# A change to a kernel

A Trainium2 kernel in raw Bass. Each change is traced through the code before it is run; then its result is given, and at the end why.

## The inputs

The reference program's inputs, by name, type and shape:

~~~text
L0_attn_x: float32 [4, 512, 128]
L0_attn_W_q: float32 [128, 128]
L0_attn_b_q: float32 [128]
L0_attn_W_k: float32 [128, 128]
L0_attn_b_k: float32 [128]
L0_attn_W_v: float32 [128, 128]
L0_attn_b_v: float32 [128]
L0_attn_W_o: float32 [128, 128]
L0_attn_b_o: float32 [128]
L0_ffn_ln1_g: float32 [128]
L0_ffn_ln1_b: float32 [128]
L0_ffn_ln2_g: float32 [128]
L0_ffn_ln2_b: float32 [128]
L0_ffn_wq: float32 [128, 128]
L0_ffn_bq: float32 [128]
L0_ffn_wk: float32 [128, 128]
L0_ffn_bk: float32 [128]
L0_ffn_wv: float32 [128, 128]
L0_ffn_bv: float32 [128]
L0_ffn_wo: float32 [128, 128]
L0_ffn_bo: float32 [128]
L0_ffn_gate_w: float32 [128, 8]
L0_ffn_gate_b: float32 [8]
L0_ffn_w1: float32 [8, 128, 512]
L0_ffn_b1: float32 [8, 512]
L0_ffn_w2: float32 [8, 512, 128]
L0_ffn_b2: float32 [8, 128]
L1_attn_w_in: float32 [384, 128]
L1_attn_b_in: float32 [384]
L1_attn_w_out: float32 [128, 128]
L1_attn_b_out: float32 [128]
L1_ffn_wi_w: float32 [512, 128]
L1_ffn_wo_w: float32 [128, 512]
L1_ffn_lora_As: float32 [8, 16, 128]
L1_ffn_lora_Bs: float32 [8, 512, 16]
L1_ffn_top_k_indices: int32 [2]
L1_ffn_top_k_values: float32 [2]
~~~

## The kernel

This version passes the check below. Parts that the changes do not touch are left out, as marked.

~~~python
from contextlib import ExitStack
import concourse.bass as bass
from concourse import mybir
F32 = mybir.dt.float32
BF16 = mybir.dt.bfloat16
I32 = mybir.dt.int32
U32 = mybir.dt.uint32
ALU = mybir.AluOpType
ACT = mybir.ActivationFunctionType
AX = mybir.AxisListType.X
P = 128
NB, S = 4, 512
TB = S // P
H, DH = 16, 8
HALF = P // 2
E, F = 8, 512
FB = F // P
TOPK = 2
RANK = 16
EPS = 1e-5
SCALE = float(1.0 / DH ** 0.5)
# ... lines 22 to 29 left out
NQK = 3
VW = DH + DH + 2
VROW = H * VW + 32 - VW
TILES = 2 * TB
SLOTS = TILES + E - 1
ROW = P + 1
# ... lines 36 to 43 stand in the diff
    True: [[(i, i * P, i * P, (i + 1) * P) for i in range(TB)],
# ... lines 45 to 60 left out
NEVER = 3e38
# ... lines 62 to 69 stand in the diff
NEXT = [("stats", 0, 0.0), ("rstd", 0, 0.0), ("norm", 0, 0.35), ("hT", 0, 0.5), ("q", 0, 0.65), ("qrem", 0, 0.7),
        ("k", 0, 0.8), ("krem", 0, 0.85), ("qmid", 0, 0.9), ("kmid", 0, 1.0), ("qlo", 0, 1.0), ("klo", 0, 1.05),
# ... lines 72 to 74 left out
STACK = [(0, 0), (0, 1), (0, 2), (1, 0), (1, 3), (1, 5), (0, 3), (0, 4), (1, 1), (1, 4), (0, 5), (1, 2)]
# ... lines 76 to 82 stand in the diff
ROUTE_ALONE = [("pick", 1.1), ("rank", 1.4), ("place", 1.45), ("place", 1.65), ("place", 1.85)], 1.7, 0.005
TILE = 0.207
UNIT = 0.26
def tiles_of(hm, at):
    jobs = []
    for t in range(SLOTS):
        up = at + TILE * t
# ... lines 90 to 104 left out
def segment(batches, causal_of, jobs):
# ... lines 106 to 130 left out
        to = min(end + LEAD, len(quads))
# ... lines 132 to 153 left out
    at = len(quads)
    while due or jobs:
# ... lines 156 to 158 left out
        slot += 1
# ... lines 160 to 172 stand in the diff
        for b in range(NB):
            jobs += norms(4 * m + b, end - 10.9 + 4 * b, BESIDE if b < NB - 1 else ALONE)
        jobs += routing(2 * m, end - 6.9, ROUTE_BESIDE) + routing(2 * m + 1, end + 1.1, ROUTE_ALONE)
        jobs += [(end - 0.8, "xload", 2 * m, None), (end + 4.0, "xload", 2 * m + 1, None)]
        jobs += tiles_of(2 * m, end + 0.75) + tiles_of(2 * m + 1, end + 4.5)
        jobs += [(end + 4.05, "yload", 4 * m + b, None) for b in range(2)] + \
            [(end + 7.75, "yload", 4 * m + b, None) for b in (2, 3)]
        jobs += [(end + 4.45, "yadd", 4 * m, None), (end + 4.55, "yadd", 4 * m + 1, None)]
        if m == 0:
            jobs += beginning(4, end + 4.6)
        else:
            jobs += [(end + 8.1, "yadd", 6, None), (end + 8.15, "yadd", 7, None)]
            for b, at in enumerate((4.5, 5.4, 8.1, 9.25)):
                jobs += norms(8 + b, end + at - 0.05, ALONE)
                jobs += dense(8 + b, end + 7.75 + 4 * UNIT * b)
            jobs += beginning(12, end + 9.0)
        plan += segment(batches, causal_of, jobs)
    end, jobs = 16, []
    for b, at in enumerate((5.5, 9.5, 14.9, 17.5)):
        jobs += norms(12 + b, at, BESIDE if b < NB - 1 else ALONE)
        jobs += dense(12 + b, (14.2, 15.4, 16.9, 18.4)[b])
        jobs += [((14.2, 15.4, 16.9, 18.4)[b] + 5 * UNIT, "send", b, None)]
    return plan + segment([12, 13, 14, 15], causal_of, jobs)
def program(nc, d):
    with ExitStack() as ctx:
        def sb(name, shape, dt=F32):
            return ctx.enter_context(nc.sbuf_tensor(name, shape, dt))
        def sem(name):
            return ctx.enter_context(nc.semaphore(name))
# ... lines 202 to 207 left out
        res = sb("res", [P, NRES, TB, ROW])
# ... lines 209 to 213 left out
        hTa = sb("hTa", [P, 2, S])
        minus_half = sb("minus_half", [P, TB])
        hT = sb("hT", [P, S])
# ... lines 217 to 234 left out
        on = sb("on", [P, TB, P])
        onT = sb("onT", [P, S])
        upd = sb("upd", [P, TB, P])
        upd2 = onT[:, :].rearrange("p (i c) -> p i c", i=TB)
        stage = sb("stage", [P, 6 * S])
        identf = sb("identf", [P, P])
        identb = sb("identb", [P, P], BF16)
        mask_q = sb("mask_q", [P, 2, 2, P], BF16)
        mask_k = sb("mask_k", [P, 2, 2, P], BF16)
# ... lines 244 to 260 stand in the diff
        pref = sb("pref", [P, TILES, E])
        score = sb("score", [P, TILES, E])
# ... lines 263 to 270 left out
        more = sb("more", [P, E, TILES])
        ntile = sb("ntile", [P, E])
        first = sb("first", [P, E])
# ... lines 274 to 281 left out
        pad_number = sb("pad_number", [P, SLOTS], U32)
# ... lines 283 to 289 stand in the diff
        YALL_AT = XS_AT + SLOTS * ROW
# ... lines 291 to 295 left out
        mid_e = stage[:, 4 * S:6 * S].rearrange("p (a b c) -> p a b c", a=2, c=P)
# ... lines 297 to 312 stand in the diff
        const_first = sem("const_first")
        const_done = sem("const_done")
# ... lines 315 to 322 stand in the diff
        x_folded = sem("x_folded")
# ... lines 324 to 328 left out
        a_full = sem("a_full")
        a_free = sem("a_free")
        b_full = sem("b_full")
        b_free = sem("b_free")
# ... lines 333 to 355 left out
        y_loaded = [sem(f"y_loaded{b}") for b in range(NB)]
# ... lines 357 to 415 stand in the diff
                at_a[ev] = ordinal["a"]
# ... lines 417 to 438 left out
        def need(eng, s, n):
            key = (eng.engine, s.name)
            if n > known.get(key, 0):
                eng.wait_ge(s, n)
                known[key] = n
        block = ctx.enter_context(nc.Block())
        def pair_of(k):
            return ps[:, 2 * (k % 2):2 * (k % 2) + 2, :]
        def a_tiles(k):
            return ps[:, 2 * (k % 2), :].rearrange("p (i c) -> p i c", c=P)
        def b_bank(o):
            return ps[:, first_b + o % nbanks_b, :]
        def b_tiles(o):
            return b_bank(o).rearrange("p (i c) -> p i c", c=P)
# ... lines 453 to 464 left out
        def need_x(eng, l):
            if 8 <= l < 12:
                need(eng, x_moe, 4 + l % NB + 1)
            else:
# ... lines 469 to 474 stand in the diff
            return divmod(number_of(hm, t) - back, SLOTS) if number_of(hm, t) >= back else None
        def last_batch(hm):
# ... lines 477 to 495 left out
        def pe_program(pe):
            for ev in plan:
                name, n, at = ev
                w = batch[n]["w"] if name in ATTENTION else None
                if name in A_JOBS:
                    ka = at_a[ev]
# ... lines 502 to 505 left out
                if name == "hT":
                    need(pe, at_norm, n + 1)
                    for i in range(TB):
                        ins = pe.transpose(b_tiles(o)[:, i, :], lnx[:, i, :], identf[:, :])
# ... lines 510 to 519 stand in the diff
                elif name == "p1":
# ... lines 521 to 572 left out
                elif name == "out":
                    need(pe, b_free, at_b[("onT", n, None)] + 1)
                    for i in range(TB):
                        ins = pe.matmul(a_tiles(ka)[:, i, :], onT[:, i * P:(i + 1) * P], w["wo"], start=True, stop=True)
                    ins.then_inc(a_full, 1)
                elif name == "lT":
                    pe.wait_ge(ln_norm, n + 1)
                    for i in range(TB):
                        ins = pe.transpose(b_tiles(o)[:, i, :], rows_of(n)[:, i, :], identf[:, :])
# ... lines 582 to 590 stand in the diff
                    pe.wait_ge(picked, n + 1)
# ... lines 592 to 616 left out
                elif name in ("fu0", "fu1"):
                    kx = int(name[2])
                    need(pe, a_free, at_a[("flip", FLIPS - 1, None)] + 1)
                    need(pe, b_free, at_b[("lT", n, None)] + 1)
                    pe.matmul(pair_of(ka)[:, 0, :] if kx else b_bank(o), wk[:, kx, at * P:(at + 1) * P], hTa[:, n % 2, :],
                              start=True, stop=True).then_inc(a_full if kx else b_full, 1)
                elif name == "fdn":
                    for k_ in range(FB):
                        pe.wait_ge(mid_done, FB * (n - 8) + k_ + 1)
                        for i in range(TB):
# ... lines 627 to 654 stand in the diff
                if name in ATTENTION:
                    N = batch[n]
                    w = N["w"]
                if name in B_JOBS:
                    o = at_b[ev]
                    need(a, b_full, o + 1)
# ... lines 661 to 673 stand in the diff
                                 scale=scale).then_inc(b_free, 1)
                elif name in ("qmid", "kmid"):
                    c_ = 0 if name == "qmid" else 1
                    need(a, rem_done[c_], n + 1)
                    a.activation(parts[:, c_, 1, :], q32[:, c_, :], ACT.Copy).then_inc(mid_cast[c_], 1)
# ... lines 679 to 681 left out
                elif name == "p2":
# ... lines 683 to 688 left out
                    for s in range(2):
                        need(a, b_full, o + s + 1)
                        a.activation(pt[:, k_ % NPT, S * s:S * s + width], b_bank(o + s)[:, 0:width],
                                     ACT.Exp).then_inc(b_free, 1)
                elif name == "evac":
                    need(a, pv_done, at_pv[final_pv(n, 2 * at + 1)] + 1)
                    if at_evac[(n, at)]:
# ... lines 696 to 702 stand in the diff
                        need(a, a_full, at_a[("out", n - 1, None)] + 1)
                        need(a, guard_done, 2 * N["guards"])
                    a.activation(onT[:, :], b_bank(o), ACT.Copy).then_inc(b_free, 1)
                elif name == "lT":
# ... lines 707 to 713 stand in the diff
                        a.activation(hTa[:, n % 2, :], b_bank(o), ACT.Copy).then_inc(b_free, 1)
                elif name == "tt":
                    if tile_before(n, at, 2):
                        need(a, b_full, at_b[("up", *tile_before(n, at, 2))] + 1)
                    a.activation(hTm[:, number_of(n, at) % 2, :], b_bank(o)[:, 0:P], ACT.Identity, bias=gcol[:, 3:4],
                                 scale=gcol[:, 2:3]).then_inc(b_free, 1)
                elif name == "up":
# ... lines 721 to 726 left out
                    ins.then_inc(b_free, 1)
                elif name == "fu0":
                    need(a, a_free, at_a[("dn", 2, SLOTS - 1)] + 1)
                    need(a, mid_done, FB * (n - 8) + at - 1)
                    a.activation(relu[:, at % 2, :], b_bank(o), ACT.Relu).then_inc(b_free, 1)
                elif name == "pads":
# ... lines 733 to 745 stand in the diff
            return eng.memset(va[i][:, :, :], 0.0)
        def one_value(eng, i, odd):
            pairs = va[i][:, :, 0:VW * H].rearrange("p k (o s c) -> p k o s c", o=2, c=VW)
            return eng.memset(pairs[:, :, odd, :, DH + 9 * odd:DH + 9 * odd + 1], 1.0)
# ... lines 750 to 753 left out
        def dve_program(v):
# ... lines 755 to 765 left out
            for ev in plan:
                name, n, at = ev
                if name in ATTENTION:
                    N = batch[n]
                    w = N["w"]
                if name in A_JOBS:
                    ka = at_a[ev]
                    need(v, a_full, ka + 1)
                if name == "stats":
# ... lines 775 to 788 left out
                        v.bn_stats(a_stats[:, j, :], tile(x, N["b"], j)).then_inc(at_stat, 1)
# ... lines 790 to 795 stand in the diff
                        need(v, b_full, at_b[("hT", n - 1, None)] + 1)
                    r_ = a_rstd2[:, :] if w["moe"] else a_rstd[:, n % NB, :]
                    for j in range(TB):
# ... lines 799 to 810 stand in the diff
                    zeros_between(v, 1).then_inc(cleared, 1)
                    ones_below(v, 1).then_inc(cleared, 1)
                elif name == "v":
# ... lines 814 to 819 stand in the diff
                        half = VW * H // 2
                        dst = va[n % 2][:, :, half * odd:half * (odd + 1)].rearrange("p k (s c) -> p k s c", c=VW)
                        for u in range(2):
# ... lines 823 to 830 stand in the diff
                    g, c_, t = at
                    need(v, m_parts, 4 * (at_quad[(n, g)] - 1))
                    if w["causal"]:
                        width = max(col + k1 - k0 for _, col, k0, k1 in PASS1[True][c_])
                        v.tensor_reduce(blockm[:, g % 2, :, t, PLACES[c_]],
                                        pair_of(ka)[:, :, 0:width].rearrange("p s (b c) -> p s b c", c=P), AX, ALU.max,
                                        negate=True).then_inc(a_free, 1)
# ... lines 838 to 845 left out
                elif name == "o":
# ... lines 847 to 853 left out
                    for odd in range(2):
                        g = 2 * at + odd
                        ins = v.tensor_tensor(on[:, :, 32 * g:32 * g + 32].rearrange("p i (j e) -> p i j e", e=DH),
# ... lines 857 to 859 left out
                                              .broadcast_to([P, TB, 4, DH]), ALU.mult)
                    ins.then_inc(a_free, 1)
# ... lines 862 to 868 stand in the diff
                        v.tensor_scalar(upd2[:, :, :], upd[:, :, :], 0.0, None, ALU.max).then_inc(guard_done, 1)
                        v.wait_ge(guard_done, 2 * N["guards"] + 1)
                        v.scalar_tensor_tensor(upd[:, :, :], upd[:, :, :], 0.0, upd2[:, :, :], ALU.min,
                                               ALU.add).then_inc(guard_done, 1)
# ... lines 873 to 886 left out
                elif name == "lnorm":
# ... lines 888 to 892 left out
                    src = res[:, n % NRES, :, 0:P] if n < 8 else tiles(x, n % NB)
                    for j in range(TB):
                        ins = v.tensor_scalar(rows_of(n)[:, j, :], src[:, j, :], l_mv[:, n % 2, j, 0:1],
# ... lines 896 to 905 stand in the diff
                    need(v, const_done, NCONST)
# ... lines 907 to 937 left out
                elif name == "place":
                    need(v, placed, n + 1)
                    step(v.tensor_tensor(last_e[:, :], first[:, :], ntile[:, :], ALU.add))
                    v.tensor_tensor(owner_c[:, :, :], count[0:1, :].rearrange("p (t o) -> p t o", o=1)
                                    .broadcast_to([1, SLOTS, E - 1]),
                                    last_e[0:1, 0:E - 1].rearrange("p (o e) -> p o e", o=1)
                                    .broadcast_to([1, SLOTS, E - 1]), ALU.is_ge).then_inc(owner_step, 1)
                    v.wait_ge(owner_step, 3 * n + 1)
                    v.tensor_reduce(ownerf[:, :], owner_c[:, :, :], AX, ALU.add).then_inc(owner_step, 1)
                    v.wait_ge(owner_step, 3 * n + 2)
                    v.tensor_copy(owner[:, SLOTS * (n % 2):SLOTS * (n % 2 + 1)], ownerf[:, :]).then_inc(owner_step, 1)
# ... lines 949 to 955 stand in the diff
                    v.tensor_copy(we[:, number_of(n, at) % NWE, :], experts[:, bass.ds(next_expert[n], 1), :]
# ... lines 957 to 971 left out
                elif name == "fu1":
# ... lines 973 to 976 left out
                    v.tensor_scalar(mid[:, at, :], pair_of(ka)[:, 0, :], 0.0, tkv[:, 1:2], ALU.max,
                                    ALU.mult).then_inc(a_free, 1)
                    need(v, a_free, ka + 1)
                    need(v, b_free, at_b[("fu0", n, at)] + 1)
                    v.scalar_tensor_tensor(mid[:, at, :], relu[:, at % 2, :], tkv[:, 0:1], mid[:, at, :], ALU.mult,
                                           ALU.add).then_inc(mid_done, 1)
                elif name == "fdn":
# ... lines 984 to 1003 stand in the diff
# ... lines 1004 to 1062 left out
        def pool_program(g_):
            for ev in plan:
                name, n, at = ev
                if name in ATTENTION:
                    N = batch[n]
                    w = N["w"]
                if name == "rstd":
# ... lines 1070 to 1077 left out
                    if w["moe"]:
# ... lines 1079 to 1083 left out
                        g_.tensor_scalar(a_tmp[:, :], a_tmp[:, :], EPS, None, ALU.add).then_inc(at_rstd, 1)
# ... lines 1085 to 1087 left out
                        g_.tensor_tensor(a_rstd2[:, :], a_tmp[:, :], r_, ALU.mult).then_inc(at_rstd, 1)
                elif name == "keep":
# ... lines 1090 to 1096 stand in the diff
                            g_.tensor_scalar(res[:, i % NRES, j, 0:P], tile(x, N["b"], j), a_mv[:, n % NB, j, 0:1],
                                             a_rstd[:, n % NB, j:j + 1], ALU.subtract, ALU.mult).then_inc(h_kept, 1)
# ... lines 1099 to 1105 left out
                elif name == "split":
# ... lines 1107 to 1113 left out
                    src = negm[:, at % 2].rearrange("p s t i -> p s (t i)")
# ... lines 1115 to 1122 left out
                elif name == "out":
# ... lines 1124 to 1129 left out
                    dst = res[:, N["moes"] % NRES, :, 0:P] if w["moe"] else tiles(x, N["b"])
# ... lines 1131 to 1138 left out
                elif name == "scatter":
# ... lines 1140 to 1144 left out
                    g_.indirect_dma_start(d["sorted"][n], bass.IndirectOffsetOnAxis(pos[:, n % 2, at:at + 1], 0),
                                          res[:, i % NRES, at % TB, :], None).then_inc(rows_sorted[i % NB], 16)
                elif name == "ysend":
                    r = number_of(n, at) % NY
                    g_.wait_ge(a_free, at_a[("dn", n, at)] + 1)
                    g_.indirect_dma_start(d["y_rows"][n], bass.IndirectOffsetOnAxis(numbers_y[:, r:r + 1], 0),
                                          ysb[:, r, :], None).then_inc(y_sent[r], 16)
        def sync_program(sp):
# ... lines 1153 to 1162 stand in the diff
                    for s in range(2):
# ... lines 1164 to 1187 stand in the diff
                    elif n == 2:
# ... lines 1189 to 1191 left out
                    for b in (0, 1):
                        sp.wait_ge(rows_sorted[2 * (n % 2) + b], 16 * TB * (n // 2 + 1))
# ... lines 1194 to 1196 left out
                elif name == "yload":
                    hm, b = n // 2, n % NB
# ... lines 1199 to 1206 left out
        def stack(eng, n, at):
# ... lines 1208 to 1219 left out
            dst, src = (qs, ks)[c_][n % NQK], parts[:, c_, part, :]
            if p_ < NPROD - 1:
                eng.dma_start(dst[p_:P:DH, :, :], src).then_inc(qk_loaded, 16)
                return
            for s in range(2):
                eng.dma_start(dst[HALF * s + p_:HALF * s + p_ + DH * (DH - 1):DH, :, :],
                              src[HALF * s:HALF * (s + 1) - DH]).then_inc(qk_loaded, 16)
# ... lines 1227 to 1248 stand in the diff
            sp.wait_ge(m_loaded, len(at_m) * 32)
        @block.gpsimd
        def _(g_):
# ... lines 1252 to 1269 left out
        @block.vector
# ... lines 1271 to 1306 stand in the diff
    d["out"] = nc.dram_tensor("out_dram", shape, F32, kind="ExternalOutput").ap()
    program(nc, d)
    return run_bass_kernel_spmd(nc, [arrays], core_ids=[0]).results[0]["out_dram"]
~~~

## The check

Each version is built for the chip and then run in the instruction-level simulator with its race detector on. The run must end, and the outputs must be finite and agree with the reference within bounds. A version can fail by a data race, a semaphore race, a deadlock, NaN or inf, wrong values, a read of memory that it has not written, or a refusal by the build. The simulator fills memory that was never written with NaN and refuses most reads of bytes that still belong to an earlier tile. The race detector takes semaphore waits and drains, with what follows from them, as order. Queue order serves between TensorE's matmuls and transposes, except in the row-tile case below; on another engine it does not order a compute instruction's write after an earlier compute instruction's read, whatever the distance. It also counts as data races, when nothing orders them, two engines on one PSUM bank and 32-partition quadrant, reads included; two matmuls from different row tiles of one tiling mode into one bank and quadrant; and two Pool instructions in which different Q7 cores both read or both write the same 16 partitions, the cores being counted from each operand's start partition. A wait on an engine's compute instruction covers its earlier compute instructions. Most reads of SBUF or PSUM bytes last written under another tensor's name are refused, padding included.

## Change 1, to the kernel above

~~~diff
--- before.py
+++ after.py
@@ -36,8 +36,11 @@
 NRES = 3
 NWE = 3
 NY = 8
-FLIPS = 2 + 2 * TOPK
+FLIPS = TOPK
 WE = 2 * F + FB + P
+C_FIRST = 2 * P + 6 + 4
+C_NEXT = C_FIRST + 4 * P + 2 * E + TOPK
+C_ALL = C_NEXT + 12 * P
 TWO_ONES = 1.0019378662109375
 PASS1 = {
     False: [[(i, 0, 0, S)] for i in range(TB)],
@@ -62,8 +65,10 @@
 LEAD = 2.0
 PREP = [("stats", 7.6), ("rstd", 7.55), ("norm", 7.1), ("hT", 6.9), ("q", 6.7), ("qrem", 6.65), ("k", 6.5),
         ("krem", 6.45), ("qmid", 6.3), ("kmid", 6.1), ("qlo", 6.05), ("klo", 5.9), ("v", 3.0), ("keep", -3.0)]
-HEAD = [("stats", 0), ("rstd", 0), ("norm", 0), ("hT", 0), ("q", 0), ("qrem", 0), ("k", 0), ("krem", 0), ("qmid", 0),
-        ("kmid", 0), ("qlo", 0), ("klo", 0), ("clear", 0), ("v", 0), ("stats", 1), ("rstd", 1), ("norm", 1)]
+HEAD = [("stats", 0), ("rstd", 0), ("norm", 0), ("stats", 1), ("rstd", 1), ("clear", 0), ("hT", 0), ("q", 0), ("qrem", 0),
+        ("k", 0), ("krem", 0), ("qmid", 0), ("kmid", 0), ("qlo", 0), ("klo", 0), ("v", 0), ("norm", 1)]
+HEAD_STACK = [(0, 0), (0, 1), (0, 2), (1, 0), (1, 3), (1, 5), (0, 3), (0, 4), (1, 1), (1, 4), (0, 5), (1, 2)]
+ON_ACT = [(1, 5), (1, 1), (1, 4), (1, 2)]
 SECOND = [("hT", 1.4), ("q", 1.3), ("qrem", 1.25), ("k", 1.15), ("krem", 1.1), ("qmid", 1.0), ("kmid", 0.9), ("qlo", 0.85),
           ("klo", 0.8), ("v", -1.0), ("keep", -7.0)]
 SECOND_STACK, SECOND_EVERY = 1.2, 0.2
@@ -76,7 +81,7 @@
 STACK_FROM, STACK_EVERY = 6.4, 0.25
 M_LATER = 4
 V_LATER = 2
-LOADS_FIRST, LOADS_FROM, LOADS_EVERY = 8, 3.1, 0.25
+LOADS_FROM, LOADS_EVERY = 3.1, 0.5
 BESIDE = [("lstats", 0.35), ("lrstd", 0.35), ("xfold", 0.55), ("lnorm", 0.8), ("lT", 1.3), ("gate", 1.7)]
 ALONE = [("lstats", 0.15), ("lrstd", 0.15), ("xfold", 0.25), ("lnorm", 0.55), ("lT", 0.8), ("gate", 1.05)]
 ROUTE_BESIDE = [("pick", 2.0), ("rank", 2.5), ("place", 2.7), ("place", 2.9), ("place", 3.1)], 3.2, 0.15
@@ -160,13 +165,12 @@
         at += 1 / 8
     assert done1 == len(pass1)
     return out
-def schedule(causal_of, loads):
-    first = [(-100.0, name, k, None) for name, k in HEAD] + [(-50.0, "stack", 0, which) for which in STACK]
+def schedule(causal_of):
+    first = [(-100.0, name, k, None) for name, k in HEAD] + [(-50.0, "stack", 0, which) for which in HEAD_STACK]
     first += [(at, "setup", i, None) for i, at in enumerate(SETUPS)]
-    first += [(-200.0 if i < LOADS_FIRST else LOADS_FROM + (i - LOADS_FIRST) * LOADS_EVERY, "load", i, None)
-              for i in range(loads)]
-    first += [(-0.9, "wflip", 0, None), (2.9, "gates", 0, None), *[(4.0 + hm, "pads", hm, None) for hm in range(4)], (8.0, "late", 0, None), (8.6, "late", 1, None)]
-    first += [(14.2 + 0.15 * f, "flip", f, None) for f in range(FLIPS)] + [(15.2, "perm", 0, None)]
+    first += [(LOADS_FROM + e * LOADS_EVERY, "load", e, None) for e in range(E)]
+    first += [*[(4.0 + hm, "pads", hm, None) for hm in range(4)], (8.0, "late", 0, None), (8.6, "late", 1, None)]
+    first += [(14.2 + 0.3 * f, "flip", f, None) for f in range(FLIPS)]
     plan = []
     for m, (batches, end) in enumerate((([0, 1, 2, 3], 16), ([4, 5, 6, 7, 8, 9, 10, 11], 32))):
         jobs = first if m == 0 else [(-0.6, "yadd", 2, None), (-0.5, "yadd", 3, None)]
@@ -244,17 +248,13 @@
         eye = sb("eye", [P, TB, HALF], BF16)
         ones_col = sb("ones_col", [P, 1])
         zero_col = sb("zero_col", [P, 1])
-        wraw = sb("wraw", [P, 8, P])
-        wT = sb("wT", [P, 4, P])
-        wperm = sb("wperm", [P, 6, P])
-        bcol = sb("bcol", [P, 6])
+        wpk = sb("wpk", [P, C_ALL])
         bcols = sb("bcols", [P, 6])
-        bvb = sb("bvb", [P, 3, P])
-        bob = sb("bob", [P, 3, P])
-        gcol = sb("gcol", [P, 4])
+        bcol, gcol = wpk[:, 2 * P:2 * P + 6], wpk[:, 2 * P + 6:C_FIRST]
+        gw_at = C_FIRST + 4 * P
+        gw, gbb = wpk[:, gw_at:gw_at + E], wpk[:, gw_at + E:gw_at + 2 * E]
+        tkv = wpk[:, gw_at + 2 * E:C_NEXT]
         experts = sb("experts", [P, E, WE])
-        gw = sb("gw", [P, E])
-        gbb = sb("gbb", [P, E])
         logit = sb("logit", [P, TILES, E])
         lmax = sb("lmax", [P, TILES])
         pref_i = sb("pref_i", [P, TILES, E], I32)
@@ -283,7 +283,6 @@
         wk = sb("wk", [P, TOPK, F])
         wo2 = sb("wo2", [P, FB, P])
         idx = sb("idx", [1, TOPK], I32)
-        tkv = sb("tkv", [P, TOPK])
         ptf = pt[:, :, :].rearrange("p a c -> p (a c)")
         we = ptf[:, 0:NWE * WE].rearrange("p (a c) -> p a c", c=WE)
         XS_AT = NWE * WE
@@ -297,16 +296,13 @@
         hTm = sb("hTm", [P, 2, P])
         relu = stage[:, 0:2 * S].rearrange("p (a c) -> p a c", a=2)
         mid = stage[:, 2 * S:6 * S].rearrange("p (a c) -> p a c", a=FB)
-        wi_raw = stage[:, 0:F].rearrange("p (a c) -> p a c", c=P)
-        wo_raw = stage[:, F:2 * F]
-        loA = stage[0:RANK, 2 * F:2 * F + TOPK * P].rearrange("p (a c) -> p a c", a=TOPK)
-        loB = stage[:, 1280:1280 + TOPK * FB * RANK].rearrange("p (a b c) -> p a b c", a=TOPK, b=FB)
-        loBT = stage[0:RANK, 1408:1408 + TOPK * F].rearrange("p (a c) -> p a c", a=TOPK)
+        lo = stage[0:RANK, 0:TOPK * (P + F)].rearrange("p (a c) -> p a c", a=TOPK)
         wiT = stage[:, 2432:2432 + F]
-        w_in = res[:, :, :, :].rearrange("p a b c -> p (a b c)")[:, 0:4 * P].rearrange("p (a c) -> p a c", c=P)
         x_loaded = sem("x_loaded")
         w_loaded = sem("w_loaded")
+        w_next = sem("w_next")
         w_rest = sem("w_rest")
+        experts_loaded = sem("experts_loaded")
         ffn_loaded = sem("ffn_loaded")
         idx_loaded = sem("idx_loaded")
         lora_loaded = sem("lora_loaded")
@@ -315,8 +311,6 @@
         cleared = sem("cleared")
         x_rest = sem("x_rest")
         set_dve = sem("set_dve")
-        w_in_loaded = sem("w_in_loaded")
-        gates_loaded = sem("gates_loaded")
         ln_stat = sem("ln_stat")
         ln_rstd = sem("ln_rstd")
         ln_norm = sem("ln_norm")
@@ -357,59 +351,24 @@
         out_done = sem("out_done")
         SETUP_COUNTS = [3, 1, 1, 7, 4, 9]
         NCONST = sum(SETUP_COUNTS)
-        W = [
-            dict(wq=wperm[:, 0, :], wk=wperm[:, 1, :], wv=wraw[:, 2, :], wo=wraw[:, 3, :], n=0,
-                 g=gcol[:, 0:1], b=gcol[:, 1:2], causal=False, moe=True, nan_guard=False),
-            dict(wq=wperm[:, 2, :], wk=wperm[:, 3, :], wv=wraw[:, 6, :], wo=wraw[:, 7, :], n=1,
-                 g=ones_col[:, :], b=zero_col[:, :], causal=True, moe=False, nan_guard=False),
-            dict(wq=wperm[:, 4, :], wk=wperm[:, 5, :], wv=wT[:, 2, :], wo=wT[:, 3, :], n=2,
-                 g=ones_col[:, :], b=zero_col[:, :], causal=True, moe=False, nan_guard=True),
-        ]
+        def layer(n, at_q, at_v, **more):
+            c = [wpk[:, at:at + P] for at in (at_q, at_q + P, at_v, at_v + P, at_v + 2 * P, at_v + 3 * P)]
+            return dict(wq=c[0], wk=c[1], wv=c[2], wo=c[3], bv=c[4], bo=c[5], n=n, **more)
+        W = [layer(0, 0, C_FIRST, g=gcol[:, 0:1], b=gcol[:, 1:2], causal=False, moe=True, nan_guard=False)] + \
+            [layer(1 + j, C_NEXT + 6 * P * j, C_NEXT + 6 * P * j + 2 * P, g=ones_col[:, :], b=zero_col[:, :], causal=True,
+                   moe=False, nan_guard=bool(j)) for j in range(2)]
         batch = [dict(b=n % NB, w=W[w]) for n, w in enumerate([0] * 4 + [1] * 4 + [0] * 4 + [2] * 4)]
         for n, N in enumerate(batch):
             N["moes"] = sum(M["w"]["moe"] for M in batch[:n])
             N["guards"] = sum(M["w"]["nan_guard"] for M in batch[:n])
         causal_of = [N["w"]["causal"] for N in batch]
-        wl = []
-        w_in_loads = [(w_in[:, 0:3, :], d["L1_attn_w_in"].rearrange("(a p) d -> p a d", p=P)),
-                      (w_in[:, 3, :], d["L1_attn_w_out"])]
-        gates = [(gw[:, :], d["L0_ffn_gate_w"]), (gbb[:, :], d["L0_ffn_gate_b"].partition_broadcast(P))]
-        rest = [(experts[:, e, 0:F], d["L0_ffn_w1"][e]) for e in range(E)]
-        b_in = d["L1_attn_b_in"]
-        def weight(j, n):
-            return wraw[:, j, :], d[n]
-        def projection_bias(c_, v_):
-            o = v_.rearrange("(t s e) -> s e t", s=2, e=DH)
-            return [(bcol[64 * s:64 * s + 64, c_:c_ + 1], o[s]) for s in range(2)]
-        wl += [weight(0, "L0_ffn_wq")] + projection_bias(0, d["L0_ffn_bq"])
-        wl += [weight(1, "L0_ffn_wk")] + projection_bias(1, d["L0_ffn_bk"])
-        wl += [weight(2, "L0_ffn_wv"), weight(3, "L0_ffn_wo")]
-        for j, n in enumerate(("L0_attn_W_q", "L0_attn_W_k", "L0_attn_W_v", "L0_attn_W_o")):
-            rest.append(weight(4 + j, n))
-        for c_, v_ in enumerate((d["L0_attn_b_q"], d["L0_attn_b_k"], b_in[0:P], b_in[P:2 * P])):
-            rest += projection_bias(2 + c_, v_)
-        for j, v_ in enumerate((d["L0_ffn_bv"], d["L0_attn_b_v"], b_in[2 * P:3 * P])):
-            (rest if j else wl).append((bvb[:, j, :], v_.partition_broadcast(P)))
-        for j, v_ in enumerate((d["L0_ffn_bo"], d["L0_attn_b_o"], d["L1_attn_b_out"])):
-            (rest if j else wl).append((bob[:, j, :], v_.partition_broadcast(P)))
-        for j, n in enumerate(("L0_ffn_ln1_g", "L0_ffn_ln1_b", "L0_ffn_ln2_g", "L0_ffn_ln2_b")):
-            (gates if j > 1 else wl).append((gcol[:, j:j + 1], d[n].rearrange("(p o) -> p o", o=1)))
-        rest += [
-            *[(experts[:, e, F:2 * F].rearrange("p (a h) -> p a h", h=P),
-               d["L0_ffn_w2"][e].rearrange("(a p) h -> p a h", p=P)) for e in range(E)],
-            *[(experts[:, :, 2 * F + a:2 * F + a + 1],
-               d["L0_ffn_b1"][:, a * P:(a + 1) * P].rearrange("e (p o) -> p e o", o=1))
-              for a in range(FB)],
-            (experts[:, :, 2 * F + FB:WE], d["L0_ffn_b2"].partition_broadcast(P)),
-            (tkv[:, :], d["L1_ffn_top_k_values"].partition_broadcast(P)),
-        ]
         at_a, at_b, at_step, at_pv, at_m, at_evac, at_quad, pv_of_step = {}, {}, {}, {}, {}, {}, {}, {}
         ordinal = dict(a=0, b=0)
         ATTENTION = ("stats", "rstd", "norm", "keep", "hT", "q", "k", "v", "qrem", "krem", "qmid", "kmid", "qlo", "klo",
                      "clear", "stack", "p1", "split", "m", "p2", "pv", "evac", "o", "onT", "out")
         A_JOBS = ("p1", "v", "o", "out", "gate", "rank", "dn", "fu1", "fdn", "flip")
-        B_JOBS = ("p2", "hT", "q", "k", "m", "onT", "lT", "tt", "up", "fu0", "wflip")
-        plan = schedule(causal_of, len(rest))
+        B_JOBS = ("p2", "hT", "q", "k", "m", "onT", "lT", "tt", "up", "fu0")
+        plan = schedule(causal_of)
         for ev in plan:
             name = ev[0]
             if name in A_JOBS:
@@ -469,6 +428,8 @@
                 need(eng, x_attn, attention_of(l) + 1)
         def last_use(l):
             return ("gate", l, None) if l < 8 else ("fu1", l, FB - 1)
+        def need_layer(eng, n):
+            need(eng, w_rest if n >= 4 else w_next, 16)
         def number_of(hm, t):
             return hm * SLOTS + t
         def tile_before(hm, t, back):
@@ -510,10 +471,12 @@
                     ins.then_inc(b_full, 1)
                 elif name in ("q", "k"):
                     need(pe, b_free, at_b[("hT", n, None)] + 1)
-                    need(pe, set_dve, 10 if n >= 4 else 0)
+                    need(pe, w_loaded, 16)
+                    need(pe, w_rest, 16 if n >= 4 else 0)
                     pe.matmul(b_bank(o), w["w" + name], hT[:, :], start=True, stop=True).then_inc(b_full, 1)
                 elif name == "v":
                     need(pe, b_free, at_b[("hT", n, None)] + 1)
+                    need_layer(pe, n)
                     for i in range(TB):
                         ins = pe.matmul(a_tiles(ka)[:, i, :], hT[:, i * P:(i + 1) * P], w["wv"], start=True, stop=True)
                     ins.then_inc(a_full, 1)
@@ -582,9 +545,8 @@
                     ins.then_inc(b_full, 1)
                 elif name == "gate":
                     need(pe, b_free, at_b[("lT", n, None)] + 1)
-                    need(pe, gates_loaded, 16 * len(gates))
                     for i in range(TB):
-                        ins = pe.matmul(pair_of(ka)[:, 0, i * E:(i + 1) * E], hTa[:, n % 2, i * P:(i + 1) * P], gw[:, :],
+                        ins = pe.matmul(pair_of(ka)[:, 0, i * E:(i + 1) * E], hTa[:, n % 2, i * P:(i + 1) * P], gw,
                                         start=True, stop=True)
                     ins.then_inc(a_full, 1)
                 elif name == "rank":
@@ -627,28 +589,10 @@
                             ins = pe.matmul(a_tiles(ka)[:, i, :], mid[:, k_, i * P:(i + 1) * P], wo2[:, k_, :],
                                             start=(k_ == 0 and i == 0), stop=(k_ == FB - 1), skip_group_check=True)
                     ins.then_inc(a_full, 1)
-                elif name == "wflip":
-                    pe.wait_ge(w_in_loaded, 32)
-                    for i in range(4):
-                        ins = pe.transpose(b_tiles(o)[:, i, :], w_in[:, i, :], identf[:, :])
-                    ins.then_inc(b_full, 1)
                 elif name == "flip":
-                    pe.wait_ge(ffn_loaded, 32)
-                    if n < 2:
-                        for i in range(FB):
-                            ins = pe.transpose(a_tiles(ka)[:, i, :], (wi_raw[:, i, :], wo_raw[:, i * P:(i + 1) * P])[n],
-                                               identf[:, :])
-                        ins.then_inc(a_full, 1)
-                    elif n < 2 + TOPK:
-                        need(pe, lora_loaded, 32 * TOPK)
-                        for i in range(FB):
-                            ins = pe.transpose(a_tiles(ka)[0:RANK, i, :], loB[:, n - 2, i, :], identf[:, :])
-                        ins.then_inc(a_full, 1)
-                    else:
-                        kx = n - 2 - TOPK
-                        need(pe, a_free, at_a[("flip", 2 + kx, None)] + 1)
-                        pe.matmul(pair_of(ka)[:, 0, :], loA[:, kx, :], loBT[:, kx, :], start=True,
-                                  stop=True).then_inc(a_full, 1)
+                    need(pe, lora_loaded, 16 * TOPK)
+                    pe.matmul(pair_of(ka)[:, 0, :], lo[:, n, 0:P], lo[:, n, P:P + F], start=True,
+                              stop=True).then_inc(a_full, 1)
         def act_program(a):
             for ev in plan:
                 name, n, at = ev
@@ -661,13 +605,14 @@
                 if name == "hT":
                     if n:
                         need(a, a_full, at_a[("v", n - 1, None)] + 1)
+                    need(a, w_loaded, 16)
                     a.activation(hT[:, :], b_bank(o), ACT.Identity, bias=w["b"], scale=w["g"]).then_inc(b_free, 1)
                 elif name in ("q", "k"):
                     c_ = 0 if name == "q" else 1
                     col = 2 * w["n"] + c_
                     scale = SCALE if name == "q" else 1.0
                     need(a, lo_done[c_], n)
-                    need(a, set_dve, 10 if n >= 4 else 0)
+                    need(a, set_dve, 2)
                     a.activation(q32[:, c_, :], b_bank(o), ACT.Identity, bias=bcols[:, col:col + 1], scale=scale)
                     need(a, qk_loaded, n * STACKED)
                     a.activation(parts[:, c_, 0, :], b_bank(o), ACT.Identity, bias=bcols[:, col:col + 1],
@@ -696,7 +641,7 @@
                         need(a, a_full, at_a[round_before(n, at)] + 1)
                     a.activation(ot[:, :], pv_bank, ACT.Copy).then_inc(pv_free, 1)
                 elif name == "stack":
-                    if at[0] == 1 and n == 0:
+                    if n == 0 and at in ON_ACT:
                         stack(a, n, at)
                 elif name == "onT":
                     if n:
@@ -707,7 +652,6 @@
                     if n >= 2:
                         need(a, a_full, at_a[last_use(n - 2)] + 1)
                     if n < 8:
-                        need(a, gates_loaded, 16 * len(gates))
                         a.activation(hTa[:, n % 2, :], b_bank(o), ACT.Identity, bias=gcol[:, 3:4],
                                      scale=gcol[:, 2:3]).then_inc(b_free, 1)
                     else:
@@ -733,13 +677,10 @@
                     need(a, const_done, NCONST)
                     a.dma_start(d["sorted"][n].rearrange("(t p) c -> p t c", p=P), sorted_rows[0])\
                         .then_inc(prefilled, 16)
-                elif name == "wflip":
-                    a.activation(wT[:, :, :].rearrange("p a c -> p (a c)"), b_bank(o), ACT.Copy).then_inc(b_free, 1)
         def first_weights(v):
-            v.wait_ge(w_loaded, 16 * len(wl))
-            scale_biases(v, 0, 2)
-            for j in range(2):
-                stacking_order(v, j, wraw[:, j, :])
+            v.wait_ge(w_loaded, 16)
+            v.tensor_copy(bcols[:, 1:6:2], bcol[:, 1:6:2]).then_inc(set_dve, 1)
+            v.tensor_scalar(bcols[:, 0:6:2], bcol[:, 0:6:2], SCALE, None, ALU.mult).then_inc(set_dve, 1)
         def ones_below(eng, i):
             return eng.memset(ks[i][:, :, :].rearrange("p t c -> p (t c)").bitcast(F32), TWO_ONES)
         def empty_values(eng, i):
@@ -790,6 +731,12 @@
                     need(v, at_stat, 8 * n + 4)
                     for j in range(TB):
                         v.bn_aggr(a_mv[:, n % NB, j, :], a_stats[:, j, :]).then_inc(at_stat, 1)
+                    if n == 0:
+                        first_weights(v)
+                        empty_values(v, 0).then_inc(cleared, 1)
+                        v.wait_ge(cleared, 2)
+                        one_value(v, 0, 0).then_inc(cleared, 1)
+                        one_value(v, 0, 1).then_inc(cleared, 1)
                 elif name == "norm":
                     need(v, at_rstd, rstd_steps(n + 1))
                     if n:
@@ -799,12 +746,6 @@
                         ins = v.tensor_scalar(lnx[:, j, :], tile(x, N["b"], j), a_mv[:, n % NB, j, 0:1], r_[:, j:j + 1],
                                               ALU.subtract, ALU.mult)
                     ins.then_inc(at_norm, 1)
-                    if n == 0:
-                        first_weights(v)
-                        empty_values(v, 0).then_inc(cleared, 1)
-                        v.wait_ge(cleared, 2)
-                        one_value(v, 0, 0).then_inc(cleared, 1)
-                        one_value(v, 0, 1).then_inc(cleared, 1)
                 elif name in ("krem", "klo") and n in (0, 4, 12):
                     remainder(v, name, n)
                 elif name == "clear":
@@ -814,6 +755,7 @@
                     if n == 0:
                         v.wait_ge(cleared, CLEARED)
                     need(v, const_done, 3 if n else 0)
+                    need_layer(v, n)
                     if n >= 2:
                         need(v, pv_done, at_pv[final_pv(n - 2, 3)] + 1)
                     for odd in range(2):
@@ -823,8 +765,8 @@
                             c0 = 64 * u + 32 * odd
                             ins = v.tensor_tensor(dst[:, :, 4 * u:4 * u + 4, 9 * odd:9 * odd + DH],
                                                   a_tiles(ka)[:, :, c0:c0 + 32].rearrange("p i (j e) -> p i j e", e=DH),
-                                                  bvb[:, w["n"]:w["n"] + 1, c0:c0 + 32]
-                                                  .rearrange("p o (j e) -> p o j e", e=DH).broadcast_to([P, TB, 4, DH]),
+                                                  w["bv"][:, c0:c0 + 32]
+                                                  .rearrange("p (o j e) -> p o j e", o=1, e=DH).broadcast_to([P, TB, 4, DH]),
                                                   ALU.add)
                     ins.then_inc(a_free, 1)
                 elif name == "p1":
@@ -862,7 +804,7 @@
                 elif name == "out":
                     if n:
                         need(v, x_attn, n)
-                    bo = bob[:, w["n"]:w["n"] + 1, :].broadcast_to([P, TB, P])
+                    bo = w["bo"].rearrange("p (o c) -> p o c", o=1).broadcast_to([P, TB, P])
                     v.tensor_tensor(upd[:, :, :], a_tiles(ka), bo, ALU.add).then_inc(a_free, 1)
                     if w["nan_guard"]:
                         need(v, a_free, ka + 1)
@@ -896,10 +838,9 @@
                                               l_rstd[:, n % 2, j:j + 1], ALU.subtract, ALU.mult)
                     ins.then_inc(ln_norm, 1)
                 elif name == "gate":
-                    need(v, gates_loaded, 16 * len(gates))
                     half = slice(TB * (n % 2), TB * (n % 2) + TB)
                     v.tensor_tensor(logit[:, half, :], pair_of(ka)[:, 0, 0:TB * E].rearrange("p (i e) -> p i e", e=E),
-                                    gbb[:, :].rearrange("p (o e) -> p o e", o=1).broadcast_to([P, TB, E]),
+                                    gbb.rearrange("p (o e) -> p o e", o=1).broadcast_to([P, TB, E]),
                                     ALU.add).then_inc(a_free, 1)
                 elif name == "pick":
                     need(v, a_free, at_a[("gate", 2 * n + 1, None)] + 1)
@@ -949,7 +890,7 @@
                     v.wait_ge(owner_step, 3 * n + 3)
                     next_expert[n] = expert_of(v, n, 0)
                 elif name == "lay":
-                    need(v, w_rest, 16 * len(rest))
+                    need(v, experts_loaded, 16 * E)
                     need(v, pv_done, at_pv[final_pv(last_batch(n), 3)] + 1)
                     if tile_before(n, at, NWE):
                         need(v, a_free, at_a[("dn", *tile_before(n, at, NWE))] + 1)
@@ -984,20 +925,9 @@
                     v.scalar_tensor_tensor(tiles(x, n % NB), a_tiles(ka), 0.5, tiles(x, n % NB), ALU.mult,
                                            ALU.add).then_inc(a_free, 1)
                 elif name == "flip":
-                    if n < 2:
-                        v.tensor_copy((wiT, wo2[:, :, :].rearrange("p a c -> p (a c)"))[n],
-                                      pair_of(ka)[:, 0, :]).then_inc(a_free, 1)
-                    elif n < 2 + TOPK:
-                        v.tensor_copy(loBT[:, n - 2, :], pair_of(ka)[0:RANK, 0, :]).then_inc(a_free, 1)
-                    else:
-                        need(v, a_free, at_a[("flip", 0, None)] + 1)
-                        v.tensor_tensor(wk[:, n - 2 - TOPK, :], pair_of(ka)[:, 0, :], wiT, ALU.add).then_inc(a_free, 1)
-                elif name == "perm":
-                    need(v, w_rest, 16 * len(rest))
-                    need(v, b_free, at_b[("wflip", 0, None)] + 1)
-                    scale_biases(v, 2, 6)
-                    for j, src in enumerate((wraw[:, 4, :], wraw[:, 5, :], wT[:, 0, :], wT[:, 1, :])):
-                        stacking_order(v, 2 + j, src)
+                    if n == 0:
+                        need(v, ffn_loaded, 32)
+                    v.tensor_tensor(wk[:, n, :], pair_of(ka)[:, 0, :], wiT, ALU.add).then_inc(a_free, 1)
         def later_constants(g_, piece):
             done = [sum(SETUP_COUNTS[:piece])]
             def const(ins):
@@ -1090,7 +1020,6 @@
                     if w["moe"]:
                         i = N["moes"]
                         need(g_, at_rstd, rstd_steps(n + 1))
-                        need(g_, b_free, at_b[("wflip", 0, None)] + 1)
                         if i >= NRES:
                             need(g_, rows_sorted[(i - NRES) % NB], 16 * TB * ((i - NRES) // NB + 1))
                         for j in range(TB):
@@ -1153,10 +1082,9 @@
             for ev in plan:
                 name, n, at = ev
                 if name == "load":
-                    dst, src = rest[n]
-                    sp.dma_start(dst, src, allow_slow_non_contiguous=True).then_inc(w_rest, 16)
+                    sp.dma_start(experts[:, n, :], d["experts"][n]).then_inc(experts_loaded, 16)
                 elif name == "stack":
-                    if not (at[0] == 1 and n == 0):
+                    if not (n == 0 and at in ON_ACT):
                         stack(sp, n, at)
                 elif name == "m":
                     need(sp, b_free, at_b[ev] + 1)
@@ -1164,24 +1092,20 @@
                         r0 = HALF * s + ROWS
                         sp.dma_start(qs[n % NQK][r0:r0 + MROWS, 2 * at:2 * at + 2, :],
                                      mrow[24 * s:24 * s + 24, :]).then_inc(m_loaded, 16)
-                elif name == "gates":
-                    for dst, src in gates:
-                        sp.dma_start(dst, src, allow_slow_non_contiguous=True).then_inc(gates_loaded, 16)
                 elif name == "late":
                     if n == 0:
                         sp.dma_start(idx[:, :], d["L1_ffn_top_k_indices"].rearrange("(o k) -> o k", o=1))\
                             .then_inc(idx_loaded, 16)
                         sp.wait_ge(prefilled, 16 * 4)
-                        sp.dma_start(wi_raw, d["L1_ffn_wi_w"].rearrange("(a p) h -> p a h", p=P)).then_inc(ffn_loaded, 16)
-                        sp.dma_start(wo_raw, d["L1_ffn_wo_w"]).then_inc(ffn_loaded, 16)
+                        sp.dma_start(wiT, d["ffn"][:, 0:F]).then_inc(ffn_loaded, 16)
+                        sp.dma_start(wo2[:, :, :].rearrange("p a c -> p (a c)"), d["ffn"][:, F:2 * F])\
+                            .then_inc(ffn_loaded, 16)
                         continue
                     sp.wait_ge(idx_loaded, 16)
                     for kx in range(TOPK):
                         which = sp.value_load(idx[0:1, kx:kx + 1], min_val=0, max_val=E - 1)
-                        sp.dma_start(loA[:, kx, :], d["L1_ffn_lora_As"][bass.ds(which, 1), :, :]
-                                     .rearrange("o r h -> (o r) h")).then_inc(lora_loaded, 16)
-                        sp.dma_start(loB[:, kx, :, :], d["L1_ffn_lora_Bs"][bass.ds(which, 1), :, :]
-                                     .rearrange("o (a p) r -> p (o a) r", p=P)).then_inc(lora_loaded, 16)
+                        sp.dma_start(lo[:, kx, :], d["lora"][bass.ds(which, 1), :, :].rearrange("o r h -> (o r) h"))\
+                            .then_inc(lora_loaded, 16)
                 elif name == "xload":
                     if n == 0:
                         need(sp, a_free, at_a[("flip", FLIPS - 1, None)] + 1)
@@ -1227,22 +1151,14 @@
             for s in range(2):
                 eng.dma_start(dst[HALF * s + NPROD:HALF * s + NPROD + 1, :, :],
                               src[HALF * (s + 1) - DH:HALF * (s + 1)]).then_inc(qk_loaded, 16)
-        def scale_biases(v, c0, c1):
-            v.tensor_copy(bcols[:, c0 + 1:c1:2], bcol[:, c0 + 1:c1:2]).then_inc(set_dve, 1)
-            v.tensor_scalar(bcols[:, c0:c1:2], bcol[:, c0:c1:2], SCALE, None, ALU.mult).then_inc(set_dve, 1)
-        def stacking_order(v, j, src):
-            v.tensor_copy(wperm[:, j, :].rearrange("p (s e t) -> p s e t", s=2, e=DH),
-                          src.rearrange("p (t s e) -> p s e t", s=2, e=DH)).then_inc(set_dve, 1)
         out_t = d["out"].rearrange("b (i p) h -> b p i h", p=P)
         @block.sync
         def _(sp):
             x_tiles = d["L0_attn_x"].rearrange("b (i p) d -> p (b i) d", p=P)
             sp.dma_start(x[:, 0:TB, :], x_tiles[:, 0:TB, :]).then_inc(x_loaded, 16)
-            for dst, src in wl:
-                sp.dma_start(dst, src, allow_slow_non_contiguous=True).then_inc(w_loaded, 16)
+            sp.dma_start(wpk[:, C_FIRST:C_NEXT], d["weights"][:, C_FIRST:C_NEXT]).then_inc(w_next, 16)
             sp.dma_start(x[:, TB:TB * NB, :], x_tiles[:, TB:, :]).then_inc(x_rest, 16)
-            for dst, src in w_in_loads:
-                sp.dma_start(dst, src).then_inc(w_in_loaded, 16)
+            sp.dma_start(wpk[:, C_NEXT:C_ALL], d["weights"][:, C_NEXT:C_ALL]).then_inc(w_rest, 16)
             sync_program(sp)
             sp.wait_ge(out_done, 16 * NB)
             sp.wait_ge(qk_loaded, len(batch) * STACKED)
@@ -1271,36 +1187,57 @@
         def _(v):
             ones_below(v, 0).then_inc(cleared, 1)
             dve_program(v)
-        SET_DVE = 2 + 2
         @block.scalar
         def _(a):
+            a.dma_start(wpk[:, 0:C_FIRST], d["weights"][:, 0:C_FIRST]).then_inc(w_loaded, 16)
             a.wait_ge(const_first, NFIRST)
             a.activation(a_tmp[:, 0:1], zero_col[:, :], ACT.Exp).then_inc(table_loaded, 1)
-            a.wait_ge(w_loaded, 16 * len(wl))
-            a.wait_ge(set_dve, SET_DVE)
             act_program(a)
         @block.tensor
         def _(pe):
             pe.wait_ge(const_first, NFIRST)
-            pe.wait_ge(w_loaded, 16 * len(wl))
-            pe.wait_ge(set_dve, SET_DVE)
             pe_program(pe)
-NAMES = ["L0_attn_x", "L0_attn_W_q", "L0_attn_b_q", "L0_attn_W_k", "L0_attn_b_k", "L0_attn_W_v", "L0_attn_b_v",
-         "L0_attn_W_o", "L0_attn_b_o", "L0_ffn_ln1_g", "L0_ffn_ln1_b", "L0_ffn_ln2_g", "L0_ffn_ln2_b", "L0_ffn_wq",
-         "L0_ffn_bq", "L0_ffn_wk", "L0_ffn_bk", "L0_ffn_wv", "L0_ffn_bv", "L0_ffn_wo", "L0_ffn_bo", "L0_ffn_gate_w",
-         "L0_ffn_gate_b", "L0_ffn_w1", "L0_ffn_b1", "L0_ffn_w2", "L0_ffn_b2", "L1_attn_w_in", "L1_attn_b_in",
-         "L1_attn_w_out", "L1_attn_b_out", "L1_ffn_wi_w", "L1_ffn_wo_w", "L1_ffn_lora_As", "L1_ffn_lora_Bs",
-         "L1_ffn_top_k_indices", "L1_ffn_top_k_values"]
 def kernel(**inputs):
     import concourse.bacc as bacc
     import numpy as np
     from concourse.bass_utils import run_bass_kernel_spmd
+    a = {name: np.ascontiguousarray(value) for name, value in inputs.items()}
+    w_in, b_in = a["L1_attn_w_in"], a["L1_attn_b_in"]
+    def heads_first(t):
+        return t.reshape(*t.shape[:-1], H // 2, 2, DH).swapaxes(-3, -2).swapaxes(-2, -1).reshape(t.shape)
+    def everywhere(v):
+        return np.broadcast_to(v, (P, v.shape[-1]))
+    projections = [(a["L0_ffn_wq"], a["L0_ffn_wk"], a["L0_ffn_wv"], a["L0_ffn_wo"]),
+                   (a["L0_attn_W_q"], a["L0_attn_W_k"], a["L0_attn_W_v"], a["L0_attn_W_o"]),
+                   (w_in[0:P].T, w_in[P:2 * P].T, w_in[2 * P:3 * P].T, a["L1_attn_w_out"].T)]
+    biases = [(a["L0_ffn_bq"], a["L0_ffn_bk"], a["L0_ffn_bv"], a["L0_ffn_bo"]),
+              (a["L0_attn_b_q"], a["L0_attn_b_k"], a["L0_attn_b_v"], a["L0_attn_b_o"]),
+              (b_in[0:P], b_in[P:2 * P], b_in[2 * P:3 * P], a["L1_attn_b_out"])]
+    columns = [heads_first(projections[0][0]), heads_first(projections[0][1])]
+    columns += [heads_first(biases[j][c]).reshape(P, 1) for j in range(3) for c in range(2)]
+    columns += [a[f"L0_ffn_ln{i}_{c}"].reshape(P, 1) for i in (1, 2) for c in ("g", "b")]
+    columns += [projections[0][2], projections[0][3], everywhere(biases[0][2]), everywhere(biases[0][3]),
+                a["L0_ffn_gate_w"], everywhere(a["L0_ffn_gate_b"]), everywhere(a["L1_ffn_top_k_values"])]
+    for j in (1, 2):
+        columns += [heads_first(projections[j][0]), heads_first(projections[j][1]), projections[j][2],
+                    projections[j][3], everywhere(biases[j][2]), everywhere(biases[j][3])]
+    packed = {
+        "L0_attn_x": a["L0_attn_x"],
+        "weights": np.concatenate(columns, axis=1),
+        "experts": np.concatenate([a["L0_ffn_w1"], a["L0_ffn_w2"].reshape(E, FB, P, P).swapaxes(1, 2).reshape(E, P, F),
+                                   a["L0_ffn_b1"].reshape(E, FB, P).swapaxes(1, 2),
+                                   np.broadcast_to(a["L0_ffn_b2"].reshape(E, 1, P), (E, P, P))], axis=2),
+        "ffn": np.concatenate([a["L1_ffn_wi_w"].T,
+                               a["L1_ffn_wo_w"].T.reshape(FB, P, P).swapaxes(0, 1).reshape(P, F)], axis=1),
+        "lora": np.concatenate([a["L1_ffn_lora_As"], a["L1_ffn_lora_Bs"].swapaxes(1, 2)], axis=2),
+        "L1_ffn_top_k_indices": a["L1_ffn_top_k_indices"],
+    }
     nc = bacc.Bacc("TRN2", target_bir_lowering=False, num_devices=1)
     arrays, d = {}, {}
-    for name in NAMES:
-        a = np.ascontiguousarray(inputs[name])
-        arrays[f"in_{name}"] = a
-        d[name] = nc.dram_tensor(f"in_{name}", a.shape, mybir.dt.from_np(a.dtype), kind="ExternalInput").ap()
+    for name, value in packed.items():
+        value = np.ascontiguousarray(value)
+        arrays[f"in_{name}"] = value
+        d[name] = nc.dram_tensor(f"in_{name}", value.shape, mybir.dt.from_np(value.dtype), kind="ExternalInput").ap()
     shape = inputs["L0_attn_x"].shape
     for name, rows, cols in (("sorted", SLOTS * P, ROW), ("y_rows", (TILES + SLOTS) * P, P)):
         d[name] = [nc.dram_tensor(f"{name}{hm}", (rows, cols), F32, kind="Internal").ap() for hm in range(4)]
~~~

### Trace

1. The hunks in order.
 - Constants: `FLIPS` 6 to 2; `C_FIRST`, `C_NEXT`, `C_ALL` added.
 - `HEAD` reordered; `HEAD_STACK`, `ON_ACT` added; load times changed.
 - `schedule`: 8 loads; wflip, gates and perm dropped; 2 flips.
 - SBUF: one `wpk` replaces wraw, wT, wperm, bcol, bvb, bob, gcol, gw, gbb and tkv.
 - `stage` views: `lo` new, `wiT` kept; `w_in` gone from `res`.
 - Semaphores: `w_next`, `experts_loaded` in; `w_in_loaded`, `gates_loaded` out.
 - `W` built by `layer`; load lists gone; `need_layer` added.
 - PE: waits in q, k, v; gate; flip is one matmul.
 - ACT: `w_loaded` in hT, `set_dve` 2 in q/k, four stacks.
 - DVE: first weights move into stats 0; v, out, gate, lay, flip altered.
 - Pool keep: one wait out. SP: loads, late, start-up.
 - Block starts, and host packing.

2. Column sums. `C_FIRST` = 256+6+4 = 266. `C_NEXT` = 266+512+16+2 = 796. `C_ALL` = 796+1536 = 2332. The host appends 128+128, six bias columns, four ln columns (266); wv, wo, bv, bo, gate_w 8, gate_b 8, values 2 (796); then two groups of 6 x 128 (2332). `layer(1 + j, C_NEXT + 6 * P * j, ...)` gives 796 and 1564, with wv 256 later, matching q, k, v, o, bv, bo. Bias order is j outer, c inner, and the reader takes `col = 2 * w["n"] + c_`. These agree. The removed tensors held 3100 columns, so space falls.

3. Is the host permutation the old one? Old: `"p (t s e) -> p s e t"`. `heads_first` reshapes to (t=8, s=2, e=8), swaps to (s, t, e), then to (s, e, t). Same. The old bias went `(t s e) -> s e t` with 64 rows per s: same. The third layer was PE transposes of w_in blocks and w_out; now `.T`. Same.

4. Experts: w1 takes 512, w2 as [p, (a h)] 512, b1 as [p, a] 4, b2 128, total 1156 = `WE`. The old targets 0:F, F:2F, 2F+a and 2F+FB: match. ffn: `wi_w.T` equals the transposed blocks. For wo, `wo_w.T.reshape(FB,P,P).swapaxes(0,1)` at [p, a, h] is wo_w[h, a*128+p], the old `wo2`. lora: A is [16,128] and B transposed [16,512], 640 columns; `lo` is 1280 wide, split in two 640s. The product A^T B^T has shape [128,512], as before.

5. First weights. The ACT queue issues `wpk[:, 0:C_FIRST]` with `w_loaded` 16, the only increment. DVE waits 16, then writes the odd and even columns of `bcols`, all six, and `set_dve` ends at 2. ACT q/k: `need(a, set_dve, 2)`. PE q: `need(pe, w_loaded, 16)`. ACT hT reads `w["b"]`, `w["g"]` after `need(a, w_loaded, 16)`; lT and tt come later on ACT and read the same columns of gcol. With scale and bias loaded before each read, this closes.

6. Second piece, columns 266:796. PE v at n=0 calls `need_layer`, so `w_next` 16; the later out and gate on PE read wo and gw after it. DVE v at n=0 also waits `w_next`; its later reads of bv, bo, gbb and tkv follow. For n=4, both wait `w_rest` 16, and PE q at 4 already does, before reading columns 796 on. For n=8..11 the layer is 0 and `w_next` was met at n=0; for n=12 `w_rest` was met at n=4. One DMA per semaphore, so no partial count can serve another wait.

7. Did the removed PE and ACT start waits carry other order? `ones_below(v, 0)` on `ks[0]` preceded `set_dve` on DVE, and stacks into `ks[0]` must follow it. Now (1,0) and (1,3) go out from SP. Their source `parts` is produced after the k evacuation, which ACT issues after `need(a, set_dve, 2)`. A wait on a DVE instruction covers earlier ones, so `ones_below` is before that evacuation. The waits inside `stack` are left out, but they must follow the part data; SP issues every (1, p) stack for later n with the same function. `HEAD_STACK` holds the same twelve pairs as `STACK`, and `ON_ACT` selects four on ACT with the negated test on SP: 12 in all, so `STACKED` holds. PE hT itself waits `at_norm`, and identf is under `const_first`.

8. DVE order at the head: ones_below 0 (`cleared` 1), stats 0, `bcols`, empty_values (2), `wait_ge(cleared, 2)`, one_value (3, 4), norm 0, stats 1, clear (zeros 5, ones 6). The relative order of `cleared` increments on DVE is unchanged, and the write of ones after zeros is still behind the wait. Could rstd 1 overwrite `a_rstd2` while norm 0 reads it? Pool rstd 1 consumes stats 1, which DVE issues after norm 0; a wait on its bn_aggr covers norm 0. The wait inside rstd is left out, but its data is `a_mv` of stats 1. Clear loses the waits of krem and klo, yet it writes `qs[1]` and `ks[1]`, which have no earlier reader, and norm 0's `at_rstd` wait stays in front.

9. Could the head deadlock? DVE needs the ACT-queue DMA (issued before any ACT wait) and, for stats 1, `x_rest`, which SP issues without a wait. Neither depends on DVE.

10. `experts_loaded`: eight DMAs, 128; lay waits `16 * E` = 128. Every slice is `experts[:, n, :]`, so the bytes read are written under that name.

11. `wiT` is columns 2432:2944 of `stage`, now written by DMA at plan time 8 instead of by DVE at 14. Is anything alive there? `mid_e` covers 2048:3072, but its tiles start after xload 0, which waits `at_a[("flip", FLIPS - 1, None)] + 1`. `mid` and `relu` are used in dense work after 32. The SP DMA follows `wait_ge(prefilled, 64)`. Some `stage` views are left out; the printed ones leave it free. `lo` 0:1280 follows the same wait on the SP queue, in columns the old loads already used then.

12. Flip: PE waits `lora_loaded` 32, two DMAs of 16, then writes pair ka. DVE n=0 waits `ffn_loaded` 32 (two DMAs), then adds PSUM and `wiT`: one PSUM input, legal. `wo2` is read by PE in fdn: PE waited at fu0/fu1 on `a_free` of flip 1, DVE passed `ffn_loaded` before that, so the chain reaches the DMA. This is the wait that moved furthest, and it closes. A-ordinals drop by 4 behind the last of the six old flips, so `k % 2` parity holds there. B loses one ordinal; banks come from `o % nbanks_b` and waits from `at_b`, rebuilt from the plan.

13. Keep loses its wait for wflip, which guarded `w_in` in `res`; that alias no longer exists, so there is nothing to guard. `allow_slow_non_contiguous` is gone, and the new DMAs move contiguous rows, so no new need arises.

14. Shapes: `w["bv"][:, c0:c0+32]` splits 1 x 4 x 8 and broadcasts to [P, 4, 4, 8]; `w["bo"]` to [P, 4, 128]; `bcol[:, 1:6:2]` is 3 columns into 3. In these operands dim 0 steps one row, and every SBUF operand among them starts at partition 0, so the quadrant warning on two inputs does not bite.

15. No fault stands. The riskiest new access is PE reading the DMA-written `wo2` in fdn, closed by `need(pe, a_free, at_a[("flip", FLIPS - 1, None)] + 1)` behind DVE's `need(v, ffn_loaded, 32)`. The remaining doubt is the hidden lines of `stack` and of `stage`'s views. The forecast is a pass.

Verdict before the run: it passes the check (chance of passing: 86 in 100).

### Result

The version passed the check. It also gave the right result on a Trainium2 chip.

## Why change 1 passed

A near version failed with a semaphore race:

~~~text
SemaphoreRace: PE (I-10339) waits for semaphore $107 lora_loaded >= 16, which can be met by SP (I-202) (incremented it to 16) and also by SP (I-216) (incremented it to 32): on hardware the wait may pass after either.
~~~

From that version to this one:

~~~diff
--- before.py
+++ after.py
@@ -591,5 +591,5 @@
                     ins.then_inc(a_full, 1)
                 elif name == "flip":
-                    need(pe, lora_loaded, 16 * (n + 1))
+                    need(pe, lora_loaded, 16 * TOPK)
                     pe.matmul(pair_of(ka)[:, 0, :], lo[:, n, 0:P], lo[:, n, P:P + F], start=True,
                               stop=True).then_inc(a_full, 1)
~~~

The easiest place to break is the pair of LoRA loads. In "late", SP runs `for kx in range(TOPK)` and issues two DMAs into `lo[:, kx, :]`, each with `.then_inc(lora_loaded, 16)`. The loop contains no wait on `lora_loaded`, so both can be in flight.

The line that keeps it right is `need(pe, lora_loaded, 16 * TOPK)`. It waits for 32, the whole sum, which is reached only when both DMAs have fully incremented.

The near version had `16 * (n + 1)`, so flip 0 waited for 16. The message says that PE I-10339 could be met by SP I-202 (to 16) or by SP I-216 (to 32). I-10339 is likely flip 0's wait, since only n = 0 asks for 16.

The Trainium skill, on DMA semaphores, gives the deciding rule. A DMA's engines finish independently, so when two DMAs in flight share a semaphore, early increments of the second can fill the count before the first has landed. `lo[:, 0, :]` could then be read incomplete.

The kernel before the change was protected in the same way: four loads and `need(pe, lora_loaded, 32 * TOPK)`, which is 64. The other new loads wait for full totals too: `ffn_loaded` 32, `experts_loaded` 128, and 16 on each single-DMA weight semaphore.

The trace in hindsight. The forecast was right. Step 12 decided the real risk when it counted `lora_loaded` as 32 from two DMAs of 16, though it gave that half a sentence and never asked whether a smaller wait would be safe. Step 15 then ranked `wo2` as the riskiest access; that chain does close, but the near run broke at the LoRA count.

One detail of step 5 is loose: `lT` and `tt` read columns 2 and 3 of `gcol`, while hT of layer 0 reads columns 0 and 1; all four arrive under `w_loaded`, so the order holds.

Steps 7, 8 and 11 rested in part on left-out lines: the waits inside `stack`, those inside rstd, and other views of `stage`. The result settles these three doubts for the simulator, and the correct output on a Trainium2 chip supports them there for that run.

To carry over. When a change cuts the loads behind a semaphore and rewrites the consumer's wait, check that, where several DMAs with no wait between them share the semaphore, it is waited on at their full total, not at a count meant for one of them.
